# A change to a kernel

A Trainium2 kernel in raw Bass for eight cores. Each change is traced through the code before it is run; then its result is given, and at the end why.

## The inputs

From the reference program:

~~~python
kernel_name = 'mk_conv_seq_d1_conv_nchw512_aa349c'
_drawn_inputs = setup_inputs
def setup_inputs(seed: int = 0):
    np.random.seed(seed)
    _w = jnp.asarray
    def _rec_inputs():
        import jax
        import jax.numpy as jnp
        _gk = jax.random.key(seed)
        x = -0.000125 + 0.9999 * jax.random.normal(jax.random.fold_in(_gk, 1), (4, 512, 128, 128), jnp.float32)
        return x
    x = _rec_inputs()
    def _L0_conv_setup():
        import jax, jax.numpy as jnp
        import numpy as np
        DIM = 512
        NB = 8
        BS = DIM // NB
        MODES = (64, 33)
        LAM = 0.01
        B, H, W = (4, 128, 128)
        def _complex_linear(zr, zi, wr, wi, br, bi):
            yr = jnp.einsum('bhwni,nij->bhwnj', zr, wr) - jnp.einsum('bhwni,nij->bhwnj', zi, wi) + br
            yi = jnp.einsum('bhwni,nij->bhwnj', zr, wi) + jnp.einsum('bhwni,nij->bhwnj', zi, wr) + bi
            return (yr, yi)
        def _softshrink(y, lam):
            return jnp.sign(y) * jnp.maximum(jnp.abs(y) - lam, 0.0)
        key = jax.random.key(seed)
        ks = jax.random.split(key, 10)
        f32 = jnp.float32
        return {'x': jax.random.normal(ks[0], (B, DIM, H, W), dtype=f32), 'w1_real': jax.random.normal(ks[1], (NB, BS, BS), dtype=f32) * 0.02, 'w1_imag': jax.random.normal(ks[2], (NB, BS, BS), dtype=f32) * 0.02, 'b1_real': jax.random.normal(ks[3], (NB, BS), dtype=f32) * 0.02, 'b1_imag': jax.random.normal(ks[4], (NB, BS), dtype=f32) * 0.02, 'w2_real': jax.random.normal(ks[5], (NB, BS, BS), dtype=f32) * 0.02, 'w2_imag': jax.random.normal(ks[6], (NB, BS, BS), dtype=f32) * 0.02, 'b2_real': jax.random.normal(ks[7], (NB, BS), dtype=f32) * 0.02, 'b2_imag': jax.random.normal(ks[8], (NB, BS), dtype=f32) * 0.02, 'fuse_w': jax.random.normal(ks[9], (DIM, DIM), dtype=f32) * 0.02}
    _L0_conv_all = _L0_conv_setup()
    _L0_conv_in = {k: v for k, v in _L0_conv_all.items() if k in ('w1_real', 'w1_imag', 'b1_real', 'b1_imag', 'w2_real', 'w2_imag', 'b2_real', 'b2_imag', 'fuse_w', )}
    del _L0_conv_all
    return {
        "x": x,
        "L0_conv_w1_real": _L0_conv_in["w1_real"],
        "L0_conv_w1_imag": _L0_conv_in["w1_imag"],
        "L0_conv_b1_real": _L0_conv_in["b1_real"],
        "L0_conv_b1_imag": _L0_conv_in["b1_imag"],
        "L0_conv_w2_real": _L0_conv_in["w2_real"],
        "L0_conv_w2_imag": _L0_conv_in["w2_imag"],
        "L0_conv_b2_real": _L0_conv_in["b2_real"],
        "L0_conv_b2_imag": _L0_conv_in["b2_imag"],
        "L0_conv_fuse_w": _L0_conv_in["fuse_w"],
    }
def setup_inputs(seed=0):
    import zlib
    import numpy as np
    out = dict(_drawn_inputs(seed))
    spreads = {}
    factors = {'L0_conv_w1_real': 8.0,
     'L0_conv_w1_imag': 8.0,
     'L0_conv_b1_real': 8.0,
     'L0_conv_b1_imag': 8.0,
     'L0_conv_w2_real': 8.0,
     'L0_conv_w2_imag': 8.0,
     'L0_conv_b2_real': 8.0,
     'L0_conv_b2_imag': 8.0}
    for name, (base, spread) in spreads.items():
        noise = np.random.default_rng([zlib.crc32(name.encode()), seed]).standard_normal(out[name].shape)
        drawn = base * np.exp(spread * noise) if base else spread * noise
        out[name] = jnp.asarray(drawn.astype(out[name].dtype))
    for name, factor in factors.items():
        out[name] = (out[name] * factor).astype(out[name].dtype)
    return out
~~~

## The kernel

This version passes the check below.

~~~python
from contextlib import ExitStack
import concourse.bass as bass
from concourse import mybir
B, C, H, W = 4, 512, 128, 128
NB, BS = 8, 64
KH, KW = 64, 33
LAM = 0.01
P = 128
CORES = 8
CB = C // P
HO = H * B // CORES
R2 = 2 * KW
SN = R2
NCONST = 2 * R2 + 2 * KH + 3 * P
FOLDS = 4
FIRST = CB - 1
XC = 16
XB = 4
X_CHUNKS = P // XC
S1_C = 8
S1_JOBS = P // S1_C
S2_JOBS = (KW + 7) // 8
LN = 352
L_JOBS = KH * KW // LN
T_JOBS = 5
KN = KW - 1
I1_KW = 4
I1_JOBS = KN // (2 * I1_KW)
EB = 4
MLP_ORDER = (("s2", 0), ("s2", 1), ("l1", 0), ("s2", 2), ("l1", 1), ("l2", 0), ("s2", 3),
             ("l1", 2), ("s2", 4), ("l2", 1), ("l1", 3), ("l2", 2), ("l1", 4), ("l2", 3), ("l1", 5),
             ("t", 0), ("t", 1), ("l2", 4), ("l2", 5))
S1_PAIR_BEFORE = (("s2", 0), ("l1", 1), ("l1", 2), ("l1", 3), ("l1", 4), ("l1", 5))
FIRST_ORDER = (("s1", 2), ("row", 0), ("s1", 6), ("s2", 0), ("s1", 2), ("s2", 1), ("s1", 2), ("l1", 0), ("s2", 2), ("l1", 1), ("l2", 0), ("s1", 2),
               ("l1", 2), ("l2", 1), ("l2", 2), ("s1", 2), ("t", 0), ("row", 1), ("next", 2), ("s2", 3), ("s2", 4), ("next", 2), ("l1", 3), ("s2", 5),
               ("next", 2), ("l1", 4), ("l2", 3), ("next", 2), ("l1", 5), ("l2", 4), ("next", 2), ("l2", 5), ("t", 1), ("next", 2))
I2_BEFORE = (("s2", 1), ("s2", 2), ("s2", 3))
ETB = 3
TH = 4
TP = TH * W
TILES = HO // TH
L_PAIRS = 3
def mlp_parts(cb, j):
    return [(j // L_PAIRS, 2 * (j % L_PAIRS) + i) if cb == 0 else (i, j) for i in range(2)]
def mlp_input(cb, j):
    return j if cb == 0 else ((j + 1) * LN - 1) // KH // 8
def results(cb, j):
    if cb == 0:
        return L_PAIRS * (j % 2) + j // 2 + 2 if j < T_JOBS - 1 else L_JOBS
    return -(-min(16 * (j // 2 + 1), KW) * KH // LN)
def s2_count(cb, j):
    return cb * S2_JOBS + (cb > 0) + j + 1
AHEAD = [(0, k) for k in range(FIRST)] + [(1, 0), (1, 1), (0, CB - 1), (1, 2), (1, CB - 1)]
PIECES = AHEAD + [(m, k) for m in range(TILES) for k in range(CB) if (m, k) not in AHEAD]
TURN = {piece: n for n, piece in enumerate(PIECES)}
def forward_jobs():
    last = CB - 1
    jobs = []
    first_s1 = iter([("s1", j, 0) for j in range(S1_JOBS)])
    def last_rows_back(cb):
        return [("i1", 3, cb), ("i0", 0, cb)]
    for cb in range(CB):
        next_s1 = iter([("s1", j, cb + 1) for j in range(S1_JOBS)] if cb < last else [])
        def some_s1(n=1):
            return [job for _, job in zip(range(n), next_s1)]
        for stage, j in FIRST_ORDER if cb == 0 else MLP_ORDER:
            if cb == 0:
                if stage == "s1":
                    jobs += [job for _, job in zip(range(j), first_s1)]
                elif stage == "next":
                    jobs += some_s1(j)
                else:
                    jobs.append((stage, j, cb))
                continue
            if cb == last and (stage, j) in I2_BEFORE:
                jobs.append(("i2", I2_BEFORE.index((stage, j)), cb))
            if (stage, j) in S1_PAIR_BEFORE:
                jobs += some_s1(2)
            jobs.append((stage, j, cb))
            if cb == last and (stage, j) == ("s2", 0):
                jobs += last_rows_back(cb - 1)
        if cb < last:
            jobs += some_s1(2)
            jobs += [("i1", 0, cb), ("i1", 1, cb), ("t", 2, cb), ("t", 3, cb), ("t", 4, cb)]
            jobs += some_s1(S1_JOBS) + [("i1", 2, cb)] + (last_rows_back(cb) if cb < last - 1 else [])
        else:
            jobs += [("i1", 0, cb), ("i1", 1, cb), ("t", 2, cb), ("t", 3, cb), ("mix", 0, cb), ("t", 4, cb), ("i1", 2, cb), ("i1", 3, cb)]
            jobs += [("mix_next", 0, cb), ("i0", 0, cb), ("i2", FIRST, cb), ("i2", FIRST + 1, cb), ("mix", 1, cb), ("i2", FIRST + 2, cb)]
            jobs += [("mix_next", 1, cb)] + [("i2", j, cb) for j in range(FIRST + 3, len(AHEAD))]
    return jobs
def slots():
    free, slot_of, before, user = [0, 1, 2, 3], [], [], {}
    for n, (stage, j, cb) in enumerate(JOBS):
        if stage == "mix_next":
            slot_of.append(None)
            before.append(None)
            continue
        slot = free.pop(0)
        if stage != "mix":
            free.append(slot)
        slot_of.append(slot)
        before.append(user.get(slot))
        user[slot] = n
        if (stage, j, cb) == ("t", 3, CB - 1):
            free = [free[0], free[2], free[3], free[1]]
    return slot_of, before, free
JOBS = forward_jobs()
SLOT, BEFORE, I2_SLOTS = slots()
DONE = {job: n + 1 for n, job in enumerate(JOBS)}
COPIES = list(JOBS)
COPIES.remove(("i1", 1, CB - 1))
COPIES.insert(COPIES.index(("t", 3, CB - 1)) + 1, ("i1", 1, CB - 1))
def spectral_mix(nc, xw, xp, mlp, bias, fuse_t, const, x_mid, out, spill, rows):
    fp32 = mybir.dt.float32
    fp32r = mybir.dt.float32r
    ALU = mybir.AluOpType
    ACT = mybir.ActivationFunctionType
    spill_store = spill.rearrange("k h (r m) c -> k (h r) m c", r=2)
    spill_load = spill.rearrange("k h m c -> k m h c")
    with ExitStack() as ctx:
        def sb(name, shape, dt=fp32):
            return ctx.enter_context(nc.sbuf_tensor(name, shape, dt))
        def sem(name):
            return ctx.enter_context(nc.semaphore(name))
        cst = sb("cst", [P, NCONST])
        f_w = [cst[:, n * SN:(n + 1) * SN] for n in range(2)]
        f_h = [cst[:, 2 * SN + n * KH:2 * SN + (n + 1) * KH] for n in range(2)]
        g_h, g_w, ident = [cst[:, 2 * SN + P * n:2 * SN + P * (n + 1)] for n in range(1, 4)]
        g_parts = sb("g_parts", [P, 2, W], fp32r)
        fuse_raw = sb("fuse_raw", [P, CB, C])
        with nc.sbuf_tensor("fold", [P, FOLDS, 2, S1_C, H // 2], fp32) as fold:
            pass
        fuse_hi = sb("fuse_hi", [P, CB, C], fp32r)
        fuse_lo = sb("fuse_lo", [P, CB, C], fp32r)
        mlp_w = sb("mlp_w", [P, 2, 4, P])
        mlp_b = sb("mlp_b", [P, 4])
        shrink_b = sb("shrink_b", [P, 2, 2])
        zero = sb("zero", [P, 4, BS])
        xbuf = sb("xbuf", [P, XB, XC * H])
        xc = xbuf[:, :, :].rearrange("p n (c s h) -> p n c s h", s=2, h=H // 2)
        xt = xbuf[:, :, :].rearrange("p n (k q) -> p n k q", k=CB)
        modes = sb("modes", [P, 2, KW * KH])
        modes_k = modes[:, :, :].rearrange("p g (m k) -> p g m k", k=KH)
        shrunk = sb("shrunk", [P, 2, 2, 2, LN])
        with nc.sbuf_tensor("V", [P, KW, P], fp32) as V:
            pass
        sb("V_first", [P, KW * P - 4 * LN])
        hid = sb("hid", [P, 2, 2, LN])
        with nc.sbuf_tensor("row_parts", [P, 2, C], fp32) as row_parts:
            pass
        E_hi = sb("E_hi", [P, EB, 2 * I1_KW, P], fp32r)
        E_lo = sb("E_lo", [P, EB, 2 * I1_KW, P], fp32r)
        e0 = sb("e0", [P, CB, HO])
        with nc.sbuf_tensor("Bw", [P, 2, R2, P], fp32) as Bw:
            pass
        et, u_hi, u_lo = [], [], []
        for m in range(2):
            et.append(sb(f"et{m}", [P, TH, C], fp32r))
        u_hi.append(sb("u_hi0", [P, CB, TP], fp32r))
        u_lo.append(sb("u_lo0", [P, CB, TP], fp32r))
        sb("Bw_rest0", [P, P * R2 - 2 * (TH * C + CB * TP)])
        et.append(sb("et2", [P, TH, C], fp32r))
        u_hi.append(sb("u_hi1", [P, CB, TP], fp32r))
        u_lo.append(sb("u_lo1", [P, CB, TP], fp32r))
        ot_even = sb("ot_even", [P, CB, TP])
        sb("Bw_rest1", [P, P * R2 - TH * C - 3 * CB * TP])
        modes_flat = modes[:, :, :].rearrange("p g n -> p (g n)")
        u_odd, ot_odd = [modes_flat[:, n * CB * TP:(n + 1) * CB * TP].rearrange("p (k q) -> p k q", q=TP) for n in range(2)]
        u = [fuse_raw[:, :, :], u_odd]
        ot = [ot_even[:, :, :], ot_odd]
        ps = ctx.enter_context(nc.psum_tensor("ps", [P, 8, 512], fp32))
        Bw_first = Bw[:, 0, :, :].rearrange("p m c -> p (m c)").rearrange("p (g m c) -> p g m c", g=2, c=BS)
        def bw_out(cb, c0):
            if cb == 0:
                return Bw_first[0:P - 1, c0 // BS, :, c0 % BS:c0 % BS + 4]
            return Bw[0:P - 1, cb % 2, :, c0:c0 + 4]
        def bank(n, half):
            return ps[:, 2 * SLOT[n] + half, :]
        def s1_out(n, half):
            return bank(n, half)[0:P - 1, 0:4 * SN].rearrange("p (c m) -> p m c", m=SN)[:, 0:R2, :]
        def slot(n, p0):
            return ps[p0:p0 + 64, 2 * SLOT[n]:2 * SLOT[n] + 2, :].rearrange("p a n -> p (a n)")
        def i2_out(m, k):
            turn = TURN[m, k]
            slot = SLOT[JOBS.index(("i2", turn, CB - 1))] if turn < len(AHEAD) else I2_SLOTS[(turn - len(AHEAD)) % 2]
            return ps[:, 2 * slot:2 * slot + 2, :].rearrange("p a n -> p (a n)").rearrange("p (h g w) -> p h g w", g=2, w=W)
        def mix_out(o):
            return bank(JOBS.index(("mix", o // 2, CB - 1)), o % 2)
        row_x_in, row_out, row_in = sem("row_x_in"), sem("row_out"), [sem(f"row_in{n}") for n in range(2)]
        fold_even, fold_odd = sem("fold_even"), sem("fold_odd")
        f_w_in, const_in, g_hi_ready, g_ready = sem("f_w_in"), sem("const_in"), sem("g_hi_ready"), sem("g_ready")
        fuse_in, fuse_hi_ready, fuse_lo_ready = sem("fuse_in"), sem("fuse_hi_ready"), sem("fuse_lo_ready")
        zeroed, w_in, b_in, wneg_ready = sem("zeroed"), sem("w_in"), sem("b_in"), sem("wneg_ready")
        negb_ready, shrink_b_ready = sem("negb_ready"), sem("shrink_b_ready")
        x_first_in = sem("x_first_in")
        x_in = [sem(f"x_in{n}") for n in range(XB)]
        job_done = sem("job_done")
        PER = {"row_act": 2, "b_act": S1_JOBS, "b_dve": S1_JOBS, "z_act": S2_JOBS, "z_dve": S2_JOBS, "h_act": L_JOBS, "y_act": L_JOBS,
               "v_act": T_JOBS - 1, "v_dve": T_JOBS, "e0_act": 1, "e_act": I1_JOBS, "e_dve": I1_JOBS, "u_ready": 0}
        evac = {n: sem(n) for n in PER}
        pos_ready, d_ready = sem("pos_ready"), sem("d_ready")
        SPILLS = 2 * 16
        spilled = [sem(f"spilled{n}") for n in range(EB)]
        head_spilled = sem("head_spilled")
        et_in = [sem(f"et_in{n}") for n in range(ETB)]
        et_early_in = [sem(f"et_early_in{n}") for n in range(ETB)]
        et_third_in = [sem(f"et_third_in{n}") for n in range(2)]
        i2_done, mix_done = sem("i2_done"), sem("mix_done")
        ux_ready, u_ready, uhi_ready, ulo_ready = sem("ux_ready"), evac["u_ready"], sem("uhi_ready"), sem("ulo_ready")
        out_ready = sem("out_ready")
        stored = [sem(f"stored{n}") for n in range(2)]
        block = ctx.enter_context(nc.Block())
        def chunk_in(eng, n):
            q = n * S1_C // XC
            if n == 0:
                eng.wait_ge(x_first_in, 16)
            else:
                eng.wait_ge(x_in[q % XB], (q // XB + 1) * 16)
        def fold_parts(n):
            c0 = n * S1_C % XC
            return [xc[:, n * S1_C // XC % XB, c0:c0 + S1_C, half, :] for half in range(2)]
        def row_load(eng, cb):
            if cb == 0:
                for g in range(2):
                    eng.dma_start(Bw_first[P - 1:P, g, :, :], rows[:, :, g * BS:(g + 1) * BS]).then_inc(row_in[0], 16)
            else:
                eng.dma_start(Bw[P - 1:P, cb % 2, :, :], rows[:, :, cb * P:(cb + 1) * P]).then_inc(row_in[cb % 2], 16)
        def spilled_modes(eng, s):
            eng.wait_ge(spilled[s % EB], (s // EB + 1) * SPILLS)
        def spilled_blocks(eng, blocks):
            for s in range(blocks * I1_JOBS - EB, blocks * I1_JOBS):
                spilled_modes(eng, s)
        def et_loads(m):
            return 1 + m // ETB * CB
        def tile_in(eng, m):
            eng.wait_ge(x_in[m % XB], (CB * X_CHUNKS // XB + m // XB + 1) * 16)
        @block.sync
        def _(sp):
            sp.dma_start(cst[:, 0:2 * SN], const[:, 0:2 * SN]).then_inc(f_w_in, 16)
            for half in range(2):
                part = slice(half * S1_C * H, (half + 1) * S1_C * H)
                sp.dma_start(xbuf[:, 0, part], xw[0, :, part]).then_inc(x_in[0] if half else x_first_in, 16)
            def spill_modes(cb, j, rows, done):
                s = cb * I1_JOBS + j
                for part, (E, ready) in enumerate(((E_hi, "e_act"), (E_lo, "e_dve"))):
                    sp.wait_ge(evac[ready], s + 1)
                    m, p0, p1 = part * KN + 2 * I1_KW * j, 2 * rows.start, 2 * rows.stop
                    sp.dma_start(spill_store[cb, p0:p1, m:m + 2 * I1_KW, :].rearrange("p m c -> p (m c)"),
                                 E[p0:p1, s % EB, :, :].bitcast(fp32).rearrange("p m c -> p (m c)")).then_inc(done, 16)
            def load_modes(m, k, done):
                sp.dma_start(et[m % ETB][:, :, k * P:(k + 1) * P].bitcast(fp32), spill_load[k, :, m * TH:(m + 1) * TH, :]).then_inc(done, 16)
            def load_chunk(q):
                sp.dma_start(xbuf[:, q % XB, :], xw[q, :, :]).then_inc(x_in[q % XB], 16)
            def load_tile(m):
                sp.dma_start(xbuf[:, m % XB, :], xp[m, :, :]).then_inc(x_in[m % XB], 16)
            load_chunk(1)
            sp.dma_start(cst[:, 2 * SN:NCONST], const[:, 2 * SN:NCONST]).then_inc(const_in, 16)
            for q in range(2, XB):
                load_chunk(q)
            for stage, j, cb in JOBS:
                if stage == "s1" and (j + 1) * S1_C % XC == 0:
                    q = cb * X_CHUNKS + (j + 1) * S1_C // XC - 1 + XB
                    sp.wait_ge(fold_even, cb * S1_JOBS + j + 1)
                    sp.wait_ge(fold_odd, cb * S1_JOBS + j + 1)
                    if q < CB * X_CHUNKS:
                        load_chunk(q)
                    else:
                        load_tile(q - CB * X_CHUNKS)
                    if q == 2 * XB - 1:
                        sp.dma_start(row_parts[:, 0, P:C], x_mid[:, P:C]).then_inc(row_x_in, 16)
                    if q == 2 * X_CHUNKS:
                        sp.dma_start(fuse_raw[:, :, :], fuse_t.rearrange("(k c) o -> c k o", c=P)).then_inc(fuse_in, 16)
                elif (stage, j, cb) in (("s2", S2_JOBS, 0), ("s2", S2_JOBS - 1, 1)):
                    sp.wait_ge(job_done, DONE[stage, j, cb])
                    sp.wait_ge(row_out, 2 * 16)
                    row_load(sp, cb + 2)
                elif stage == "i1" and cb < FIRST:
                    spill_modes(cb, j, range(HO), spilled[j % EB])
                elif (stage, j, cb) == ("s2", S2_JOBS - 1, CB - 2):
                    sp.wait_ge(job_done, DONE[stage, j, cb])
                    spilled_blocks(sp, FIRST - 1)
                    for m in range(2):
                        for k in range(FIRST - 1):
                            load_modes(m, k, et_early_in[m])
                elif (stage, j, cb) == ("s2", 1, CB - 1):
                    spilled_blocks(sp, FIRST)
                    for m in range(2):
                        load_modes(m, FIRST - 1, et_third_in[m])
                elif (stage, j, cb) == ("s2", S2_JOBS - 1, CB - 1):
                    sp.wait_ge(job_done, DONE[stage, j, cb])
                    for k in range(FIRST):
                        load_modes(2, k, et_early_in[2])
            head, tail = range(2 * TH), range(2 * TH, HO)
            for j in range(I1_JOBS - 2):
                spill_modes(CB - 1, j, range(HO), spilled[j % EB])
            for j in range(I1_JOBS - 2, I1_JOBS):
                spill_modes(CB - 1, j, head, head_spilled)
            for j in range(I1_JOBS - 2):
                spilled_modes(sp, FIRST * I1_JOBS + j)
            sp.wait_ge(head_spilled, 2 * SPILLS)
            for m in range(2):
                load_modes(m, FIRST, et_in[m])
            for j in range(I1_JOBS - 2, I1_JOBS):
                spill_modes(CB - 1, j, tail, spilled[j % EB])
            spilled_blocks(sp, CB)
            load_modes(2, FIRST, et_in[2])
            def store(m, k0, k1):
                sp.wait_ge(out_ready, m * CB + k1)
                sp.dma_start(out[m, :, k0 * TP:k1 * TP], ot[m % 2][:, k0:k1, :].rearrange("p k q -> p (k q)")).then_inc(stored[m % 2], 16)
            for m in range(ETB, TILES):
                last_read = TURN[m - ETB, CB - 1]
                if last_read < len(AHEAD):
                    sp.wait_ge(job_done, DONE["i2", last_read, CB - 1])
                else:
                    sp.wait_ge(i2_done, last_read + 1 - len(AHEAD))
                for k in range(CB):
                    load_modes(m, k, et_in[m % ETB])
                if m >= XB:
                    store(m - XB, 0, CB)
                    load_tile(m)
            for m in range(TILES - XB, TILES - 1):
                store(m, 0, CB)
            for k in range(CB):
                store(TILES - 1, k, k + 1)
            for n in range(2):
                sp.wait_ge(stored[n], (TILES // 2 + (n == (TILES - 1) % 2) * (CB - 1)) * 16)
        @block.tensor
        def _(pe):
            mm = nc.tensor.matmul
            def taken(stage, j, cb):
                n = j + 1
                counts = {"row": {"row_act": n}, "s1": {"b_act": n, "b_dve": n}, "s2": {"z_act": n, "z_dve": n}, "l1": {"h_act": n}, "l2": {"y_act": n},
                          "t": {"v_act": min(n, T_JOBS - 1), "v_dve": n}, "i0": {"e0_act": n}, "i1": {"e_dve": n}, "i2": {"u_ready": n}, "mix": {}, "mix_next": {}}[stage]
                if stage == "s2":
                    return {"z_act": s2_count(cb, j), "z_dve": s2_count(cb, j)}
                return {name: cb * PER[name] + v for name, v in counts.items()}
            def inverse_w(m, k):
                turn = TURN[m, k]
                if turn == 0:
                    pe.wait_ge(g_ready, 1)
                if m < 2 and k < FIRST - 1:
                    pe.wait_ge(et_early_in[m], (FIRST - 1) * 16)
                elif m < 2 and k < FIRST:
                    pe.wait_ge(et_third_in[m], 16)
                elif m < ETB and k < FIRST:
                    pe.wait_ge(et_early_in[m], FIRST * 16)
                else:
                    pe.wait_ge(et_in[m % ETB], et_loads(m) * 16)
                if turn >= len(AHEAD) + 2:
                    pe.wait_ge(u_ready, turn - 1)
                elif turn >= len(AHEAD):
                    user = max(n for n in range(len(JOBS)) if SLOT[n] == I2_SLOTS[turn - len(AHEAD)])
                    for name, v in taken(*JOBS[user]).items():
                        pe.wait_ge(evac[name], v)
                for h in range(TH):
                    last = mm(i2_out(m, k)[:, h, :, :], et[m % ETB][:, h, k * P:(k + 1) * P], g_parts[:, :, :], start=True, stop=True)
                return last
            def mix(m, o, k):
                w_hi, w_lo = fuse_hi[:, k, o * P:(o + 1) * P], fuse_lo[:, k, o * P:(o + 1) * P]
                mm(mix_out(o), w_hi, u_hi[m % 2][:, k, :], start=(k == 0), stop=False)
                mm(mix_out(o), w_hi, u_lo[m % 2][:, k, :], start=False, stop=False)
                return mm(mix_out(o), w_lo, u_hi[m % 2][:, k, :], start=False, stop=(k == CB - 1))
            def parts_ready(m, k):
                pe.wait_ge(uhi_ready, TURN[m, k] + 1)
                pe.wait_ge(ulo_ready, TURN[m, k] + 1)
            def forward_job(n, stage, j, cb):
                def wait_for(inputs):
                    before = taken(*JOBS[BEFORE[n]]) if BEFORE[n] is not None else {}
                    for name in {**before, **inputs}:
                        pe.wait_ge(evac[name], max(before.get(name, 0), inputs.get(name, 0)))
                if stage == "s1":
                    wait_for({})
                    step = cb * S1_JOBS + j
                    pe.wait_ge(fold_even, step + 1)
                    pe.wait_ge(fold_odd, step + 1)
                    for i in range(S1_C):
                        for odd in range(2):
                            h0 = odd * H // 2
                            last = mm(bank(n, i // 4)[h0:h0 + H // 2, (i % 4) * SN:(i % 4 + 1) * SN],
                                      fold[:, step % FOLDS, odd, i, :], f_w[odd], start=True, stop=True)
                elif stage == "row":
                    wait_for({})
                    pe.wait_ge(row_x_in, (j + 1) * 16)
                    c0, c1 = (P, C) if j else (0, P)
                    last = mm(bank(n, 0)[0:R2, c0:c1], f_w[0], row_parts[:, 0, c0:c1], start=True, stop=True)
                elif stage == "s2":
                    wait_for(taken("s1", S1_JOBS // 2 - 1 if cb == 0 and j < 3 else S1_JOBS - 1, cb))
                    if j == 0:
                        pe.wait_ge(row_in[cb % 2], (2, 1, 3, 2)[cb] * 16)
                    if j == 0 and cb == 0:
                        pe.wait_ge(const_in, 16)
                    g, a = j // 3, j % 3
                    if cb == 0 and a == 2:
                        for r in range(2):
                            last = mm(bank(n, r)[0:BS, 0:KH], Bw_first[:, g, r * KW + KN, :], f_h[r], start=True, stop=True)
                    else:
                        for i in range(8 if cb == 0 else min(8, KW - 8 * j)):
                            kw = 16 * a + 2 * i if cb == 0 else 8 * j + i
                            for r in range(2):
                                o = bank(n, i // 4)[:, i % 4 * P + r * KH:i % 4 * P + (r + 1) * KH]
                                for p in range(2):
                                    if cb == 0:
                                        w = Bw_first[:, g, r * KW + kw + p, :]
                                    else:
                                        w = Bw[:, cb % 2, r * KW + kw, p * BS:(p + 1) * BS]
                                    last = mm(o[p * BS:(p + 1) * BS], w, f_h[r], start=True, stop=True)
                elif stage in ("l1", "l2"):
                    parts = mlp_parts(cb, j)
                    if stage == "l1":
                        layer, src = 0, [modes[:, g, chunk * LN:(chunk + 1) * LN] for g, chunk in parts]
                        wait_for(taken("s2", mlp_input(cb, j), cb))
                    else:
                        layer, src = 2, [hid[:, j % 2, i, :] for i in range(2)]
                        wait_for(taken("l1", j, cb))
                    if j == 0:
                        pe.wait_ge(wneg_ready, cb + 1)
                    for i in range(2):
                        last = mm(bank(n, i)[:, 0:LN], mlp_w[:, cb % 2, layer + parts[i][0], :], src[i], start=True, stop=True)
                elif stage == "t":
                    wait_for({})
                    if j % 2 == 0 or cb == 0:
                        pe.wait_ge(d_ready, cb * L_JOBS + results(cb, j))
                    cols = [(j % 2, 16 * (j // 2) + 2 * i) for i in range(8)] if j < T_JOBS - 1 else [(0, KW - 2), (1, KW - 2)]
                    for i, (g, kw) in enumerate(cols):
                        last = nc.tensor.transpose(bank(n, i // 4)[:, (i % 4) * P:(i % 4 + 1) * P],
                                                   modes[:, g, kw * KH:(kw + 2) * KH], ident)
                elif stage == "i0":
                    wait_for(taken("t", T_JOBS - 1, cb))
                    last = mm(bank(n, 0)[:, 0:P], V[:, KN, :], g_h, start=True, stop=True)
                elif stage == "i2":
                    wait_for({})
                    last = inverse_w(*PIECES[j])
                elif stage == "mix_next":
                    for k in range(FIRST):
                        last = mix(0, 2 * j + 1, k)
                elif stage == "mix":
                    wait_for({})
                    if j == 0:
                        pe.wait_ge(fuse_hi_ready, 1)
                        pe.wait_ge(fuse_lo_ready, 1)
                    for k in range(FIRST):
                        parts_ready(0, k)
                    for k in range(FIRST):
                        last = mix(0, 2 * j, k)
                else:
                    kw0 = 2 * I1_KW * j
                    wait_for(taken("t", 2 * (kw0 // 16) + 1, cb))
                    for i in range(2):
                        last = mm(bank(n, i), g_h, V[:, kw0 + i * I1_KW:kw0 + (i + 1) * I1_KW, :], start=True, stop=True)
                last.then_inc(job_done, 1)
            pe.wait_ge(f_w_in, 16)
            for n, job in enumerate(JOBS):
                forward_job(n, *job)
            for m in range(TILES):
                for o in range(CB):
                    if m + 1 < TILES and (m + 1, o) not in AHEAD:
                        inverse_w(m + 1, o).then_inc(i2_done, 1)
                    if m == 0:
                        if o == 0:
                            parts_ready(0, CB - 1)
                        mix(0, o, CB - 1).then_inc(mix_done, 1)
                        continue
                    pe.wait_ge(out_ready, (m - 1) * CB + o + 1)
                    for k in range(CB):
                        if o == 0:
                            parts_ready(m, k)
                        last = mix(m, o, k)
                    last.then_inc(mix_done, 1)
        @block.scalar
        def _(act):
            copy = nc.scalar.activation
            def raise_u(m, k):
                act.wait_ge(u_ready, TURN[m, k] + 1)
                if m >= 2:
                    act.wait_ge(mix_done, (m - 1) * CB)
                copy(u_hi[m % 2][:, k, :], u[m % 2][:, k, :], ACT.Copy).then_inc(uhi_ready, 1)
            def forward_job(n, stage, j, cb):
                if stage in ("mix", "mix_next"):
                    return
                if stage == "i2":
                    if j >= FIRST:
                        raise_u(*PIECES[j])
                    elif j:
                        raise_u(*PIECES[j - 1])
                    return
                act.wait_ge(job_done, DONE[stage, j, cb])
                if stage == "s1":
                    copy(bw_out(cb, S1_C * j), s1_out(n, 0), ACT.Copy).then_inc(evac["b_act"], 1)
                elif stage == "row":
                    c0, c1 = (P, C) if j else (0, P)
                    copy(row_parts[0:R2, 1, c0:c1], bank(n, 0)[0:R2, c0:c1], ACT.Copy).then_inc(evac["row_act"], 1)
                    act.wait_ge(evac["row_act"], j + 1)
                    act.dma_start(rows[0, :, c0:c1], row_parts[0:R2, 1, c0:c1]).then_inc(row_out, 16)
                elif stage == "s2":
                    z = slot(n, 0).rearrange("p (m r h) -> p r m h", r=2, h=KH)
                    if cb == 0:
                        g, a = j // 3, j % 3
                        if a == 2:
                            copy(modes_k[0:64, g, KN, :], bank(n, 0)[0:64, 0:KH], ACT.Copy).then_inc(evac["z_act"], 1)
                        else:
                            copy(modes_k[0:64, g, 16 * a:16 * a + 16:2, :], z[:, 0, :, :], ACT.Copy)
                            copy(modes_k[64:128, g, 16 * a:16 * a + 16:2, :], z[:, 1, :, :], ACT.Copy).then_inc(evac["z_act"], 1)
                        return
                    m = min(8, KW - 8 * j)
                    copy(modes_k[0:64, 0, 8 * j:8 * j + m, :], z[:, 0, 0:m, :], ACT.Copy)
                    copy(modes_k[64:128, 0, 8 * j:8 * j + m, :], z[:, 1, 0:m, :], ACT.Copy).then_inc(evac["z_act"], 1)
                elif stage == "l1":
                    if j == 0:
                        act.wait_ge(b_in, (cb + 1) * 16)
                    for i, (g, _) in enumerate(mlp_parts(cb, j)):
                        last = copy(hid[:, j % 2, i, :], bank(n, i)[:, 0:LN], ACT.Gelu, bias=mlp_b[:, g:g + 1])
                    last.then_inc(evac["h_act"], 1)
                elif stage == "l2":
                    step = cb * L_JOBS + j
                    if step >= 2:
                        act.wait_ge(d_ready, step - 1)
                    if j == 0:
                        act.wait_ge(shrink_b_ready, cb + 1)
                    for sign in range(2):
                        for i, (g, _) in enumerate(mlp_parts(cb, j)):
                            last = copy(shrunk[:, j % 2, sign, i, :], bank(n, i)[:, 0:LN], ACT.Relu, scale=1.0 - 2 * sign,
                                        bias=shrink_b[:, sign, g:g + 1])
                    last.then_inc(evac["y_act"], 1)
                elif stage == "t":
                    if j < T_JOBS - 1:
                        m, c = 16 * (j // 2), BS * (j % 2)
                        d = slot(n, 0).rearrange("p (i r c) -> p i r c", r=2, c=BS)
                        copy(V[0:64, m:m + 16:2, c:c + BS], d[:, :, 0, :], ACT.Copy)
                        copy(V[64:128, m:m + 16:2, c:c + BS], d[:, :, 1, :], ACT.Copy).then_inc(evac["v_act"], 1)
                elif stage == "i0":
                    copy(e0[:, cb, :], bank(n, 0)[:, 0:P:2], ACT.Copy, scale=1.0 / W).then_inc(evac["e0_act"], 1)
                else:
                    s = cb * I1_JOBS + j
                    if s >= EB:
                        spilled_modes(act, s - EB)
                    both = ps[:, 2 * SLOT[n]:2 * SLOT[n] + 2, :].rearrange("p a (m c) -> p (a m) c", c=P)
                    copy(E_hi[:, s % EB, :, :], both, ACT.Copy).then_inc(evac["e_act"], 1)
            act.dma_start(row_parts[:, 0, 0:P], x_mid[:, 0:P]).then_inc(row_x_in, 16)
            for job in COPIES:
                n = JOBS.index(job)
                if job == ("s1", 5, 0):
                    act.wait_ge(row_out, 16)
                    row_load(act, 0)
                if job == ("s2", 4, 0):
                    act.wait_ge(row_out, 2 * 16)
                    row_load(act, 1)
                if job == ("t", 0, 0):
                    act.wait_ge(const_in, 16)
                    copy(g_parts[:, 0, :], g_w, ACT.Copy).then_inc(g_hi_ready, 1)
                if job == ("l1", 2, CB - 1):
                    raise_u(0, FIRST - 1)
                forward_job(n, *job)
                if job == ("s1", S1_JOBS - 1, CB - 1):
                    act.wait_ge(fuse_in, 16)
                    copy(fuse_hi[:, :, :], fuse_raw[:, :, :], ACT.Copy).then_inc(fuse_hi_ready, 1)
            for m, k in PIECES[len(AHEAD):]:
                raise_u(m, k)
        @block.vector
        def _(dve):
            copy = nc.vector.tensor_copy
            def form_u(m, k, ahead=False):
                s = TURN[m, k]
                if ahead:
                    dve.wait_ge(job_done, DONE["i2", s, CB - 1])
                else:
                    dve.wait_ge(i2_done, s + 1 - len(AHEAD))
                if s == 0:
                    dve.wait_ge(fuse_lo_ready, 1)
                if k == 0:
                    tile_in(dve, m)
                if (m, k) in ((0, 0), (0, FIRST)):
                    dve.wait_ge(evac["e0_act"], CB if k else FIRST)
                if m >= 2:
                    dve.wait_ge(uhi_ready, TURN[m - 2, k] + 1)
                    dve.wait_ge(ulo_ready, TURN[m - 2, k] + 1)
                rows = u[m % 2][:, k, :].rearrange("p (h w) -> p h w", w=W)
                x_in_tile = xt[:, m % XB, k, :].rearrange("p (h w) -> p h w", w=W)
                for h in range(TH):
                    last = nc.vector.scalar_tensor_tensor(rows[:, h, :], i2_out(m, k)[:, h, 0, :], e0[:, k, m * TH + h:m * TH + h + 1],
                                                          x_in_tile[:, h, :], ALU.add, ALU.add)
                last.then_inc(ux_ready, 1)
                dve.wait_ge(ux_ready, s + 1)
                nc.vector.tensor_tensor(rows, i2_out(m, k)[:, :, 1, :], rows, ALU.add).then_inc(u_ready, 1)
            def forward_job(n, stage, j, cb):
                if stage in ("i0", "mix", "mix_next", "l1", "row"):
                    return
                if stage == "i2":
                    form_u(*PIECES[j], ahead=True)
                    return
                if stage == "l2":
                    step = cb * L_JOBS + j
                    dve.wait_ge(evac["y_act"], step + 1)
                    if cb == 0:
                        g, chunk = mlp_parts(cb, j)[0]
                        z = modes[:, g, chunk * LN:(chunk + 2) * LN].rearrange("p (i n) -> p i n", n=LN)
                    else:
                        z = modes[:, :, j * LN:(j + 1) * LN]
                    nc.vector.tensor_tensor(z, shrunk[:, j % 2, 0, :, :], z, ALU.subtract).then_inc(pos_ready, 1)
                    dve.wait_ge(pos_ready, step + 1)
                    nc.vector.tensor_tensor(z, z, shrunk[:, j % 2, 1, :, :], ALU.subtract).then_inc(d_ready, 1)
                    return
                if stage == "i1":
                    s = cb * I1_JOBS + j
                    dve.wait_ge(evac["e_act"], s + 1)
                    if s >= EB:
                        spilled_modes(dve, s - EB)
                    both = ps[:, 2 * SLOT[n]:2 * SLOT[n] + 2, :].rearrange("p a (m c) -> p (a m) c", c=P)
                    nc.vector.tensor_tensor(E_lo[:, s % EB, :, :], both, E_hi[:, s % EB, :, :].bitcast(fp32),
                                            ALU.subtract).then_inc(evac["e_dve"], 1)
                    return
                dve.wait_ge(job_done, DONE[stage, j, cb])
                if stage == "s1":
                    copy(bw_out(cb, S1_C * j + 4), s1_out(n, 1)).then_inc(evac["b_dve"], 1)
                    step = cb * S1_JOBS + j
                    if step % 2 and step + 1 < CB * S1_JOBS:
                        fold_back(step + 1)
                        fold_back(step + 2)
                elif stage == "s2":
                    z = slot(n, 64).rearrange("p (m r h) -> p r m h", r=2, h=KH)
                    if cb == 0:
                        g, a = j // 3, j % 3
                        if a == 2:
                            copy(modes_k[64:128, g, KN, :], bank(n, 1)[0:64, 0:KH]).then_inc(evac["z_dve"], 1)
                        else:
                            copy(modes_k[0:64, g, 16 * a + 1:16 * a + 16:2, :], z[:, 0, :, :])
                            copy(modes_k[64:128, g, 16 * a + 1:16 * a + 16:2, :], z[:, 1, :, :]).then_inc(evac["z_dve"], 1)
                        return
                    m = min(8, KW - 8 * j)
                    copy(modes_k[0:64, 1, 8 * j:8 * j + m, :], z[:, 0, 0:m, :])
                    copy(modes_k[64:128, 1, 8 * j:8 * j + m, :], z[:, 1, 0:m, :]).then_inc(evac["z_dve"], 1)
                else:
                    d = slot(n, 64).rearrange("p (i r c) -> p i r c", r=2, c=BS)
                    if j < T_JOBS - 1:
                        m, c = 16 * (j // 2), BS * (j % 2)
                        copy(V[0:64, m + 1:m + 16:2, c:c + BS], d[:, :, 0, :])
                        copy(V[64:128, m + 1:m + 16:2, c:c + BS], d[:, :, 1, :]).then_inc(evac["v_dve"], 1)
                    else:
                        v = V[:, KW - 1, :].rearrange("p (i c) -> p i c", c=BS)
                        copy(v[0:64], d[:, 0:2, 0, :])
                        copy(v[64:128], d[:, 0:2, 1, :]).then_inc(evac["v_dve"], 1)
            def fold_back(n):
                chunk_in(dve, n)
                there, back = fold_parts(n)
                nc.vector.tensor_tensor(fold[:, n % FOLDS, 1, :, :], there, back, ALU.subtract).then_inc(fold_odd, 1)
            fold_back(0)
            fold_back(1)
            for job in COPIES:
                n = JOBS.index(job)
                if job == ("t", 1, 0):
                    dve.wait_ge(g_hi_ready, 1)
                    nc.vector.tensor_tensor(g_parts[:, 1, :], g_w, g_parts[:, 0, :].bitcast(fp32), ALU.subtract).then_inc(g_ready, 1)
                if job == ("s2", 0, CB - 1):
                    dve.wait_ge(fuse_hi_ready, 1)
                    nc.vector.tensor_tensor(fuse_lo[:, :, :], fuse_raw[:, :, :], fuse_hi[:, :, :].bitcast(fp32),
                                            ALU.subtract).then_inc(fuse_lo_ready, 1)
                forward_job(n, *job)
            def finish(m, o):
                if m >= 2 and o == 0:
                    dve.wait_ge(stored[m % 2], m // 2 * 16)
                dve.wait_ge(mix_done, m * CB + o + 1)
                nc.vector.tensor_tensor(ot[m % 2][:, o, :], mix_out(o), xt[:, m % XB, o, :], ALU.add).then_inc(out_ready, 1)
            for m in range(TILES):
                for k in range(CB):
                    if m + 1 < TILES and (m + 1, k) not in AHEAD:
                        form_u(m + 1, k)
                    if k:
                        finish(m, k - 1)
                finish(m, CB - 1)
        @block.gpsimd
        def _(pool):
            nc.gpsimd.memset(zero[:, :, :], 0.0).then_inc(zeroed, 1)
            pool.wait_ge(zeroed, 1)
            def fold_up(cb, j0, j1):
                for n in range(cb * S1_JOBS + j0, cb * S1_JOBS + j1):
                    chunk_in(pool, n)
                    if n >= FOLDS:
                        pool.wait_ge(job_done, DONE["s1", (n - FOLDS) % S1_JOBS, (n - FOLDS) // S1_JOBS])
                    there, back = fold_parts(n)
                    nc.gpsimd.tensor_tensor(fold[:, n % FOLDS, 0, :, :], there, back, ALU.add).then_inc(fold_even, 1)
            def ask_weights(cb):
                if cb >= 2:
                    pool.wait_ge(evac["y_act"], (cb - 1) * L_JOBS)
                pool.dma_start(mlp_w[:, cb % 2, :, :], mlp[cb, :, :, :]).then_inc(w_in, 16)
            def negate_weights(cb, folded):
                w = mlp_w[:, cb % 2, :, :]
                pool.wait_ge(w_in, cb * 16 + 16)
                pool.wait_ge(fold_even, folded)
                if cb:
                    pool.wait_ge(shrink_b_ready, cb)
                nc.gpsimd.tensor_tensor(w[64:128, :, 0:BS], zero[64:128, :, :], w[64:128, :, 0:BS],
                                        ALU.subtract).then_inc(wneg_ready, 1)
            def load_bias(cb):
                if cb:
                    pool.wait_ge(evac["y_act"], cb * L_JOBS)
                pool.dma_start(mlp_b[:, :], bias[cb, :, :]).then_inc(b_in, 16)
                pool.wait_ge(b_in, cb * 16 + 16)
                pool.wait_ge(wneg_ready, cb + 1)
                nc.gpsimd.tensor_tensor(shrink_b[:, 1, :], zero[:, 0, 0:2], mlp_b[:, 2:4], ALU.subtract).then_inc(negb_ready, 1)
                nc.gpsimd.tensor_scalar(shrink_b[:, 0, :], mlp_b[:, 2:4], LAM, None, ALU.subtract)
                pool.wait_ge(negb_ready, cb + 1)
                nc.gpsimd.tensor_scalar(shrink_b[:, 1, :], shrink_b[:, 1, :], LAM, None, ALU.subtract).then_inc(shrink_b_ready, 1)
            for cb in range(CB):
                early = S1_JOBS // 2 if cb == 0 else FOLDS
                fold_up(cb, 0, early)
                ask_weights(cb)
                negate_weights(cb, cb * S1_JOBS + early)
                pool.wait_ge(wneg_ready, cb + 1)
                if cb == 0:
                    load_bias(cb)
                fold_up(cb, early, S1_JOBS)
                if cb:
                    load_bias(cb)
            for m, k in PIECES:
                pool.wait_ge(uhi_ready, TURN[m, k] + 1)
                if m >= 2:
                    pool.wait_ge(mix_done, (m - 1) * CB)
                nc.gpsimd.tensor_tensor(u_lo[m % 2][:, k, :], u[m % 2][:, k, :], u_hi[m % 2][:, k, :].bitcast(fp32),
                                        ALU.subtract).then_inc(ulo_ready, 1)
def fold_rows():
    there = list(range(1, H // 2)) + [0]
    return there + [H - h for h in there[:-1]] + [H // 2]
def transform_tables(shift):
    import numpy as np
    rows = (np.arange(H) + shift) % H
    t = 2 * np.pi * np.outer(rows, np.arange(KH)) / H
    f = 2 * np.pi * np.outer(np.arange(W), np.roll(np.arange(KW), -1)) / W
    back_h = t[0:HO].T
    back_w = f[:, :KN].T
    g_h = np.stack([np.concatenate([np.cos(back_h), -np.sin(back_h)], 0), np.concatenate([np.sin(back_h), np.cos(back_h)], 0)], 2)
    g_w = np.concatenate([np.cos(back_w), np.cos(back_w), -np.sin(back_w), -np.sin(back_w)], 0) * 2 / H
    q = 2 * np.pi * np.outer(fold_rows()[0:H // 2], np.arange(KH)) / H
    even, odd = np.cos(q), np.sin(q)
    odd[-1] = (-1.0) ** np.arange(KH) - 1
    odd_im = -odd
    odd_im[-1] = odd[-1]
    parts = [np.concatenate([np.cos(f), -np.sin(f)], 1) / W, np.concatenate([-np.sin(f), np.cos(f)], 1) / W,
             np.concatenate([even, odd], 0), np.concatenate([even, odd_im], 0),
             g_h.reshape(P, P), g_w, np.eye(P)]
    return np.concatenate(parts, 1).astype(np.float32)
def kernel(x, L0_conv_w1_real, L0_conv_w1_imag, L0_conv_b1_real, L0_conv_b1_imag,
           L0_conv_w2_real, L0_conv_w2_imag, L0_conv_b2_real, L0_conv_b2_imag, L0_conv_fuse_w):
    import numpy as np
    import concourse.bacc as bacc
    from concourse.bass_utils import run_bass_kernel_spmd
    def stacked(wr, wi):
        wr, wi = np.asarray(wr), np.asarray(wi)
        return np.concatenate([np.concatenate([wr, wi], 2), np.concatenate([wi, wr], 2)], 1)
    layers = [stacked(L0_conv_w1_real, L0_conv_w1_imag), stacked(L0_conv_w2_real, L0_conv_w2_imag)]
    mlp = np.stack([w.reshape(CB, 2, P, P) for w in layers], 1).transpose(0, 3, 1, 2, 4).reshape(CB, P, 4, P)
    biases = [np.concatenate([np.asarray(r), np.asarray(i)], 1) for r, i in
              ((L0_conv_b1_real, L0_conv_b1_imag), (L0_conv_b2_real, L0_conv_b2_imag))]
    bias = np.stack([v.reshape(CB, 2, P) for v in biases], 1).transpose(0, 3, 1, 2).reshape(CB, P, 4)
    shared = {"mlp": np.ascontiguousarray(mlp), "bias": np.ascontiguousarray(bias),
              "fuse_t": np.ascontiguousarray(np.asarray(L0_conv_fuse_w).T)}
    x = np.asarray(x)
    in_maps = []
    for core in range(CORES):
        image, shift = core // 2, core % 2 * HO
        rolled = np.concatenate([x[image][:, shift:], x[image][:, :shift]], 1)
        folded = x[image][:, fold_rows()]
        xw = folded.reshape(CB * X_CHUNKS, XC, H, W).transpose(0, 3, 1, 2).reshape(CB * X_CHUNKS, W, XC * H)
        x_mid = x[image][:, H // 2].T
        xp = rolled[:, 0:HO].reshape(CB, P, TILES, TP).transpose(2, 1, 0, 3).reshape(TILES, P, CB * TP)
        in_maps.append({"xw": np.ascontiguousarray(xw), "xp": np.ascontiguousarray(xp), **shared, "const": transform_tables(shift), "x_mid": np.ascontiguousarray(x_mid)})
    nc = bacc.Bacc("TRN2", target_bir_lowering=False, num_devices=CORES)
    aps = [nc.dram_tensor(n, a.shape, mybir.dt.float32, kind="ExternalInput").ap() for n, a in in_maps[0].items()]
    out = nc.dram_tensor("out", (TILES, P, CB * TP), mybir.dt.float32, kind="ExternalOutput").ap()
    spill = nc.dram_tensor("spill", (CB, HO, 4 * KN, P), mybir.dt.float32, kind="Internal").ap()
    rows = nc.dram_tensor("rows", (1, R2, C), mybir.dt.float32, kind="Internal").ap()
    spectral_mix(nc, *aps, out, spill, rows)
    r = run_bass_kernel_spmd(nc, in_maps, core_ids=list(range(CORES)))
    halves = [r.results[core]["out"].reshape(TILES, P, CB, TP).transpose(2, 1, 0, 3).reshape(C, HO, W) for core in range(CORES)]
    return np.stack([np.concatenate(halves[2 * b:2 * b + 2], 1) for b in range(B)])
~~~

## The check

Each version is built for the chip and then run in the instruction-level simulator with its race detector on. The run must end, and the outputs must be finite and agree with the reference within bounds. A version can fail by a data race, a semaphore race, a deadlock, NaN or inf, wrong values, a read of memory that it has not written, or a refusal by the build. The simulator fills memory that was never written with NaN and refuses most reads of bytes that still belong to an earlier tile.

## Change 1, to the kernel above

~~~diff
--- before.py
+++ after.py
@@ -612,7 +612,7 @@
                 if stage == "s1":
                     copy(bw_out(cb, S1_C * j + 4), s1_out(n, 1)).then_inc(evac["b_dve"], 1)
                     step = cb * S1_JOBS + j
-                    if step % 2 and step + 1 < CB * S1_JOBS:
+                    if step % 2 and step + 1 < S1_JOBS:
                         fold_back(step + 1)
                         fold_back(step + 2)
                 elif stage == "s2":
@@ -677,6 +677,8 @@
                         pool.wait_ge(job_done, DONE["s1", (n - FOLDS) % S1_JOBS, (n - FOLDS) // S1_JOBS])
                     there, back = fold_parts(n)
                     nc.gpsimd.tensor_tensor(fold[:, n % FOLDS, 0, :, :], there, back, ALU.add).then_inc(fold_even, 1)
+                    if cb:
+                        nc.gpsimd.tensor_tensor(fold[:, n % FOLDS, 1, :, :], there, back, ALU.subtract).then_inc(fold_odd, 1)
             def ask_weights(cb):
                 if cb >= 2:
                     pool.wait_ge(evac["y_act"], (cb - 1) * L_JOBS)
@@ -685,6 +687,8 @@
                 w = mlp_w[:, cb % 2, :, :]
                 pool.wait_ge(w_in, cb * 16 + 16)
                 pool.wait_ge(fold_even, folded)
+                if cb:
+                    pool.wait_ge(fold_odd, folded)
                 if cb:
                     pool.wait_ge(shrink_b_ready, cb)
                 nc.gpsimd.tensor_tensor(w[64:128, :, 0:BS], zero[64:128, :, :], w[64:128, :, 0:BS],
~~~

### Trace

1. The diff, in order.
 - VectorE `forward_job`, stage `s1`: the guard becomes `step + 1 < S1_JOBS`, which limits which `fold_back` calls run. It touches `fold[:, n % 4, 1]` and `fold_odd`.
 - GpSimd `fold_up`: when `cb` is nonzero, a subtract writes `fold[:, n % 4, 1]` and increments `fold_odd`.
 - GpSimd `negate_weights`: when `cb` is nonzero, a wait on `fold_odd` for `folded` is added.

2. Who writes which odd fold? VectorE issues 0 and 1 up front, then at odd steps 1, 3, ..., 13 it issues step+1 and step+2. Step 13 gives 14 and 15; step 15 fails `16 < 16`. GpSimd writes n = 16..63. Together these are 64 folds, each written once, so the last PE wait, `fold_odd` at 64, can be reached.

3. Operands of the new subtract: `there` and `back` are fp32 SBUF slices [128, 8, 64], and the output has the same shape. No PSUM is involved, and `negate_weights` already runs an fp32 subtract of SBUF operands on GpSimd, so the operation is legal there. The neighbouring add writes half 0 and the subtract writes half 1, so the pair is disjoint, and both only read xbuf.

4. Could the new write hit bytes PE still reads? For n = 16 the slot is 0, last used by fold 12. The line `pool.wait_ge(job_done, DONE["s1", (n - FOLDS) % S1_JOBS, ...])` waits for s1 job 12 of cb 0. For n = 40 it waits for s1 job 4 of cb 2, and for n = 63 for job 11 of cb 3. PE completes in order, so those bytes are free. VectorE's write of fold 12 was counted before s1 12 could run, provided the count means what it says.

5. Chunk reuse: SP reloads a buffer after `fold_even` and `fold_odd` both reach `cb * S1_JOBS + j + 1`. For later blocks both counts come from GpSimd, after the reads. Chunk 8, needed by n = 16, has q = 8, requested at j = 9 of cb 0 once both counts reach 10. It can therefore be resident well before VectorE reaches fold 14.

6. Does `fold_odd` keep its meaning at the hand-over? PE waits `pe.wait_ge(fold_odd, step + 1)`: 14 for step 13, 15 for step 14, 16 for step 15. The increments up to 16 should come from VectorE folds 0..15, and GpSimd's first should be the 17th.
 - VectorE issues folds 14 and 15 only after `dve.wait_ge(job_done, DONE["s1", 13, 0])` and its copy of job 13.
 - GpSimd reaches n = 16 after its cb 0 folds. Its n = 15 needs s1 11, and n = 16 needs chunk 8 and s1 12. None of these waits mentions fold 14 or 15.
 - s1 12 proves only `fold_odd` at 13, which is folds 0..12. Even fold 13 is not proved finished.

7. Running that with numbers: folds 0..13 give 14. GpSimd's n = 16 subtract may then make it 15 while VectorE is still at job 13's copy. PE's wait for 15 at step 14 passes on that increment, and the matmul reads `fold[:, 2, 1]` before fold 14 is written there, so it sees fold 10. n = 17 waits for s1 13 and could supply 16 in the same way.

8. Does something else close it? The other PE wait, `fold_even` at 15, is met by GpSimd's add for n = 14 and orders nothing on VectorE. The b_act/b_dve evacuations attach to PSUM slots. Step 14 reuses some earlier job's slot, and l1, l2 and s2 jobs lie between 13 and 14 in `FIRST_ORDER` (`("l1", 2), ("l2", 1), ("l2", 2)`). With four slots rotating, job 14's predecessor is job 13 or near it: the sequence is s1 13, l1 2, l2 1, l2 2, s1 14, so the predecessor is s1 13. PE therefore waits for `b_dve` at 14, the copy of job 13. That copy precedes fold 14 on VectorE and says nothing of the fold finishing. The question stays open in the code, so the fault stands.

9. The new wait in `negate_weights`: for cb 1 `folded` is 20. VectorE gives 16 and GpSimd's 16..19 give 4, so it is reached. It comes after the increments of n = 16..19 and cannot order them against VectorE's. For cb 2 the value is 36, all reachable. GpSimd needs s1 15 for n = 19, and s1 15 needs only VectorE's folds, so there is no cycle.

10. Later blocks: only GpSimd increments, one per n, in order. The aliases of `fold` (`fuse_hi`, `fuse_lo`) are written after the last s1 job, which has consumed every odd fold.

11. Weighing: the build and progress look sound, and later blocks are clean. The fault is two engines incrementing `fold_odd` with no order between VectorE's folds 13..15 and GpSimd's 16 and 17, while PE waits for 14, 15 and 16 on it. The unordered read of the fold buffer follows from that ambiguous wait. The forecast is a semaphore race on `fold_odd`, ahead of a data race, and wrong values only on an unlucky timing.

Verdict before the run: it fails with a semaphore race (chance of passing: 5 in 100).

### Result

The version failed with a semaphore race.

~~~text
SemaphoreRace: Pool (I-6026) increments semaphore 105:fold_odd from 14 to 15 and is not ordered after SP (I-80)'s wait for it >= 14, which can be met by DVE (I-4874) (incremented it to 14) and also by this update: on hardware the wait may pass after either.
~~~

## Trying a fix

Step 6 found this: SP's wait for 14 at s1 job 13 counts DVE's fold 13, yet Pool's 14-to-15 update, its n = 16 subtract, follows only s1 12. The first Pool increment must follow all 16 DVE increments; one wait there supplies that.

~~~diff
--- before.py
+++ after.py
@@ -679,4 +679,6 @@
                     nc.gpsimd.tensor_tensor(fold[:, n % FOLDS, 0, :, :], there, back, ALU.add).then_inc(fold_even, 1)
                     if cb:
+                        if n == S1_JOBS:
+                            pool.wait_ge(fold_odd, S1_JOBS)
                         nc.gpsimd.tensor_tensor(fold[:, n % FOLDS, 1, :, :], there, back, ALU.subtract).then_inc(fold_odd, 1)
             def ask_weights(cb):
~~~

Only VectorE can supply the first 16 counts, so every wait up to 16 names its own folds and GpSimd's updates come after them. The added wait could deadlock, but folds 14 and 15 need s1 13 and chunk 7, and neither needs a GpSimd fold past 15. Buffer reuse and the 64 total stay as they were. A hidden second fault is the remaining risk, and it looks small. Chance of passing: 93 in 100.

The patched version passed the check.

The pass confirms that the one wait ends the race and deadlocks nothing; the patched version was not run on a chip. The patch cures the fault and gives up the overlap of fold 16's subtract, and of the Pool work behind it, with folds 13 to 15. No other place needs mending. Step 6 found the missing order but named only PE's waits; SP's wait for 14 comes from the message. "follows only s1 12" omits chunk 8, whose load needs ten folds. Order after the waits for up to 16 would also do.

## Why change 1 failed

Where every increment is 1, as on `fold_odd`, an increment that a wait for at least a count did not count is safe only when ordered after that wait or after the increments it counted. The message applies this to one pair; the code supplies the arithmetic. In the original kernel VectorE alone incremented `fold_odd`, in queue order.

A chip can be harmed (not run). If Pool supplies the 14th count, SP may reload `xbuf` slot 2 with chunk 10 while fold 13 still reads chunk 6.

The trace in hindsight. The forecast before the first run was right, and step 6 decided it.

Step 11 falls short in "GpSimd's 16 and 17". n = 18 waits for s1 14, which needs fold 14 but not fold 15, so its increment is also unordered with VectorE's last one and the wait for 16. The range is at least 16 to 18. Step 8 is false in "l1, l2 and s2 jobs lie between 13 and 14": the three jobs it quotes are one l1 and two l2, with no s2; the predecessor it derives, s1 13, is right. Step 9 is false in "s1 15 needs only VectorE's folds": s1 15 also waits for `fold_even` at 16, which Pool supplies. Those adds precede n = 16 on Pool, so its finding of no cycle holds.

Step 5 quoted the condition of SP's reload, but steps 6, 7 and 11 followed only PE's waits; the reported wait is SP's. The early PE read in step 7 follows from the same shared count; no run shows it separately, and the added wait closes it too. The patched version's pass supports the legality of the Pool subtract and the absence of a deadlock.

To carry over. When part of a counted job moves to a second engine that increments the same semaphore, find the last count proved before the new engine's first increment, then check every waiter on that semaphore, DMA reloads included, for a value above it.
